# A change to a kernel

A Trainium2 kernel in raw Bass. Each change is traced through the code before it is run; then its result is given, and at the end why.

## The inputs

From the reference program:

~~~python
kernel_name = 'mk_vit_tower_d1_tok_img1024_r4_3bfeac'
~~~

The reference program's inputs, by name, type and shape:

~~~text
x: float32 [16, 4, 128, 256]
L0_tok_w1: float32 [32, 128]
L0_tok_b1: float32 [32]
L0_tok_w2: float32 [512, 32]
L0_tok_b2: float32 [512]
L0_attn_W_qkv: float32 [768, 256]
L0_attn_b_qkv: float32 [768]
L0_attn_W_o: float32 [256, 256]
L0_attn_b_o: float32 [256]
L0_ffn_gate_w: float32 [64, 256]
L0_ffn_gate_bias: float32 [64]
L0_ffn_eg_w: float32 [64, 128, 256]
L0_ffn_eu_w: float32 [64, 128, 256]
L0_ffn_ed_w: float32 [64, 256, 128]
L0_ffn_sg_w: float32 [256, 256]
L0_ffn_su_w: float32 [256, 256]
L0_ffn_sd_w: float32 [256, 256]
~~~

## The kernel

This version passes the check below. Parts that the changes do not touch are left out, as marked.

~~~python
import concourse.bass as bass
from concourse import mybir
from contextlib import ExitStack
F32 = mybir.dt.float32
BF16 = mybir.dt.bfloat16
I32 = mybir.dt.int32
ALU = mybir.AluOpType
ACT = mybir.ActivationFunctionType
AX = mybir.AxisListType.X
SP, PE, POOL = mybir.EngineType.SP, mybir.EngineType.PE, mybir.EngineType.Pool
SCALAR, VECTOR = mybir.EngineType.Activation, mybir.EngineType.DVE
P = 128
NB = 16
NG = 4
D = 256
KT = D // P
TOKENS = NB * P
# ... lines 18 to 21 left out
E, INTER, TOPK = 64, 128, 6
EG, TOPG = 8, 4
EPS = 1e-5
BIG = 3.0e38
# ... lines 26 to 29 left out
W_AT, TO_AT = D, D + 1
# ... lines 31 to 38 left out
NY = 4
NFIN = 6
NROW = 4
# ... lines 42 to 46 left out
C_AT = {}
for _name, _n in (("ident", P), ("tri", P), ("tri_t", P), ("pick", GH), ("before", P), ("half", 2), ("term", 3), ("ebase", E),
                  ("dest", NB * TOPK), ("spill", 1 + NY), ("upto", E), ("tile", NTAB)):
    C_AT[_name] = (_at, _n)
    _at += _n
C_COLS = _at
def wait(eng, sem, n):
    if not isinstance(n, int) or n > 0:
        eng.wait_ge(sem, n)
def build(nc, x, w1t, b1, w2t, b2, wqkv, bqkv, wo, bo, gate, gbias, sgu, sd, wexp, const, out):
    ds = bass.ds
    slots_dram = nc.dram_tensor("slot_rows", (SLOTS + DEAD * P, ROW), F32, kind="Internal").ap()
    y_dram = nc.dram_tensor("y_rows", (TOKENS * TOPK + NY * P, D), F32, kind="Internal").ap()
    with ExitStack() as ctx:
# ... lines 61 to 66 left out
        const_sb = sb("const_sb", [P, C_COLS])
        def c(name, rows=P):
            at, n = C_AT[name]
# ... lines 70 to 91 left out
        gate_sb = sb("gate_sb", [P, KT, E])
# ... lines 93 to 103 left out
        h_all = sb("h_all", [P, NB, D])
        st = sb("st", [P, 2, 6])
        mv = sb("mv", [P, 2, 2])
        rs = sb("rs", [P, 2, 2])
# ... lines 108 to 110 left out
        mrs = sb("mrs", [P, 2, 2])
# ... lines 112 to 120 left out
        shift_t = sb("shift_t", [P, P], BF16)
# ... lines 122 to 124 left out
        o_sb = sb("o_sb", [P, D])
        ont = sb("ont", [P, KT, P])
# ... lines 127 to 134 left out
        top8 = sb("top8", [P, 9])
        topr = sb("topr", [P, E + 2])
        tsum = sb("tsum", [P, 1])
        tinv = sb("tinv", [P, 2])
        sel_b = sb("sel_b", [P, 2, E], BF16)
        selsum = sb("selsum", [P, E + 1], BF16)
        key = sb("key", [P, E])
        key8 = sb("key8", [P, 8])
# ... lines 143 to 158 left out
        more_turns = sb("more_turns", [1, 1], I32)
# ... lines 160 to 163 left out
        early_rows = xring[:].rearrange("p (i k) n -> p i k n", k=TOPK)
        def row_of(img):
            n = img % NROW
            return row[:, n, :, :] if n < NROW - 2 else early_rows[:, n - NROW + 2, :, :]
# ... lines 168 to 170 left out
        x2t_all = x_sb[:].rearrange("p b g d -> p (b g) d")
        at = NB * D
        sth = flat[:, at:at + 2 * 2 * D].rearrange("p (m n) -> p m n", m=2)
        at += 2 * 2 * D
        sht = flat[:, at:at + 4 * 2 * D].rearrange("p (t m n) -> p t m n", t=2, m=2)
        at += 4 * 2 * D
        fin_sb = flat[:, at:at + NFIN * TOPK * D].rearrange("p (i k n) -> p i k n", k=TOPK, n=D)
# ... lines 178 to 181 left out
        psQ, psO, psA, psX, psC = ps[0:4], ps[4], ps[5], ps[6], ps[7]
# ... lines 183 to 185 left out
        def S(name):
            if name not in s:
                s[name] = sem(name)
            return s[name]
        weights_in = {name: S(f"{name}_in") for name in ("w1", "b1", "w2", "b2", "wqkv", "bqkv", "wo", "bo", "gbias",
                                                         "gate", "sgu", "sd")}
        const_in = S("const_in")
        x_in = [S(f"x_in{i}") for i in range(7)]
        for name in ("consts_ready", "sum_act", "sum_dve", "tok_chain", "tok_hid", "tok_tanh",
                     "tok_h", "bv_spread", "bv_projected", "bias_joined", "tok_w", "tok_shift", "tok_exp",
# ... lines 196 to 202 stand in the diff
                     "tab_ready", "xt_done", "xt_ready",
                     "up_done", "silu_done", "h_ready", "h_turned", "ht_ready", "down_done", "pads_zero", "pads_ready", "y_ready",
                     "fin_half", "fin_pair", "fin_ready"):
            S(name)
        scattered = [S(f"scattered{i}") for i in range(NROW)]
        padded = S("padded")
        w_in = [S(f"w_in{q}") for q in range(U)]
        xt_in = [S(f"xt_in{q}") for q in range(U)]
        y_out = [S(f"y_out{a}") for a in range(NY)]
        stored = S("stored")
        fin_in = [S(f"fin_in{j}") for j in range(NFIN)]
# ... lines 214 to 217 left out
        PARTS = ((0, 1), (1, 4), (4, 8), (8, 12), (12, NB))
        PART_AT = {0: 2, 3: 3, 7: 4}
        ACT_SUMS = {-3: (0, 1, 2), -1: (4, 5), 0: (8,), 1: (9,), 2: (10, 11), 3: (12,), 4: (13,), 5: (14,), 6: (15,)}
        DVE_SUMS = {-3: (3,), -1: (6, 7)}
        def part_at(part):
            bank, col = ((psA, 0), (psX, 0), (psC, 0), (psC, E), (psC, E))[part]
# ... lines 224 to 227 left out
        def has(b, lo=0, hi=NB - 1):
            return not isinstance(b, int) or lo <= b <= hi
# ... lines 230 to 252 left out
        def _(sp):
            def load_image(j):
                sp.dma_start(x_sb[:, j, :, :], x[j].rearrange("g c d -> c g d")).then_inc(x_in[j], 16)
            load_image(0)
            sp.dma_start(w1_sb[:], w1t).then_inc(weights_in["w1"], 16)
            sp.dma_start(b1_sb[:], b1).then_inc(weights_in["b1"], 16)
            sp.dma_start(w2_sb[:], w2t).then_inc(weights_in["w2"], 16)
            sp.dma_start(b2_sb[:], b2).then_inc(weights_in["b2"], 16)
            load_image(1)
            sp.dma_start(const_sb[:], const).then_inc(const_in, 16)
            load_image(2)
            load_image(3)
            sp.dma_start(wqkv_sb[:], wqkv).then_inc(weights_in["wqkv"], 16)
            sp.dma_start(bqkv_sb[:], bqkv).then_inc(weights_in["bqkv"], 16)
            sp.dma_start(wo_sb[:], wo).then_inc(weights_in["wo"], 16)
            sp.dma_start(bo_sb[:], bo.to_broadcast([P, D])).then_inc(weights_in["bo"], 16)
            for j in range(1, 4):
                sp.dma_start(x_sb[:, 4 * j:4 * j + 4, :, :].rearrange("p b g d -> p (b g) d"),
                             x[4 * j:4 * j + 4].rearrange("b g c d -> c (b g) d")).then_inc(x_in[3 + j], 16)
            sp.dma_start(gbias_sb[:], gbias.to_broadcast([P, E])).then_inc(weights_in["gbias"], 16)
            sp.dma_start(gate_sb[:], gate).then_inc(weights_in["gate"], 16)
            sp.dma_start(sgu_sb[:], sgu).then_inc(weights_in["sgu"], 16)
            sp.dma_start(sd_sb[:], sd).then_inc(weights_in["sd"], 16)
            sp.wait_ge(S("pads_ready"), 1)
            sp.dma_start(slots_dram[0:SLOTS, :].rearrange("(e r) n -> r e n", e=E)[0:P],
                         pads[:, 0:1, :].to_broadcast([P, E, ROW])).then_inc(padded, 16)
            for k in range(0, DEAD, NY):
                sp.dma_start(slots_dram[SLOTS + k * P:SLOTS + (k + NY) * P, :].rearrange("(a r) n -> r a n", a=NY),
                             pads[:, 1:1 + NY, :]).then_inc(padded, 16)
            sp.wait_ge(padded, 16 + 16 * (DEAD // NY))
            for n in range(NROW):
                sp.wait_ge(scattered[n], 16 * TOPK * NB // NROW)
            sp.wait_ge(S("tab_ready"), TABLES)
            def load_tile(t):
                u, uq = t + 1, (t + 1) % U
                at, slot, ex, fresh = loaded(tab_i[0:1, ds(u, 1), :].rearrange("p a b -> p (a b)"), SP,
                                             (SLOTS + (DEAD - 1) * P, RING - 1, E - 1, 1))
                wait(sp, S("down_done"), u - RING + 1)
                sp.dma_start(wring[:, ds(slot, 1), :], wexp[ds(ex, 1)].rearrange("a p d -> p a d"),
# ... lines 292 to 308 stand in the diff
            nc.gpsimd.memset(pads[:], 0.0).then_inc(S("pads_zero"), 1)
            pool.wait_ge(S("pads_zero"), 1)
            nc.gpsimd.tensor_copy(pads[:, :, TO_AT:TO_AT + 1].rearrange("p a o -> p (a o)").bitcast(I32),
                                  c("spill").bitcast(I32)).then_inc(S("pads_ready"), 1)
            def roots(lo, hi, n, to):
                nc.gpsimd.tensor_tensor(rs[:, to, lo:hi], rv[:, lo:hi], minus_half[:, lo:hi], ALU.pow).then_inc(
                    S("rooted"), 1)
                pool.wait_ge(S("rooted"), n)
                nc.gpsimd.tensor_tensor(mrs[:, to, lo:hi], nm[:, lo:hi], rs[:, to, lo:hi], ALU.mult).then_inc(
                    S("root_ready"), 1)
            nc.gpsimd.memset(minus_half[:], -0.5).then_inc(S("half_set"), 1)
            pool.wait_ge(S("half_set"), 1)
            for n in range(2):
                pool.wait_ge(S("var_ready"), 2 * n + 2)
                roots(n, n + 1, n + 1, 1)
            pool.wait_ge(S("bias_joined"), 1)
            def split(ins, n):
                ins.then_inc(S("bias_split"), 1)
                pool.wait_ge(S("bias_split"), n)
# ... lines 328 to 336 left out
            nc.gpsimd.tensor_tensor(bo_rows[:], bo_term[:, 0, :], bo_term[:, 2, :], ALU.add).then_inc(
                S("bias_rows"), 1)
            def step(b, par):
                e = b - 3
                def scatter(choices):
                    for k in choices:
                        nc.gpsimd.indirect_dma_start(
                            out=slots_dram,
                            out_offset=bass.IndirectOffsetOnAxis(ap=slot_ix[:, e % NROW, k:k + 1], axis=0),
# ... lines 346 to 359 stand in the diff
            image_loop(pool, step, -2, NB + 2)
            pool.wait_ge(S("tab_ready"), TABLES)
            def scatter_tile(t):
                q, a = t % U, t % NY
                pool.wait_ge(S("y_ready"), t + 1)
                wait(pool, y_out[a], 16 * (t // NY))
                pool.sem_inc(S("pool_step"), 1)
                nc.gpsimd.indirect_dma_start(
                    out=y_dram,
                    out_offset=bass.IndirectOffsetOnAxis(ap=xring[:, q, TO_AT:TO_AT + 1].bitcast(I32), axis=0),
                    in_=y[:, a, :], in_offset=None, bounds_check=TOKENS * TOPK + NY * P - 1,
# ... lines 371 to 373 left out
        def _(act):
            summed = [0]
            def sum_image(b):
                act.wait_ge(x_in[min(b, 3 + b // 4)], 16)
                if summed[0]:
                    act.wait_ge(S("sum_act"), summed[0])
                summed[0] += 1
                nc.scalar.activation(junk, x_sb[:, b, :, :].rearrange("p g d -> p (g d)"), ACT.Identity,
                                     accum_out=xsum[:, b:b + 1]).then_inc(S("sum_act"), 1)
            def mixing_tanh(part):
                lo, hi = PARTS[part]
                act.wait_ge(S("tok_hid"), 2 * part + 1)
                nc.scalar.activation(gel[:, 3, lo:hi], gel[:, 2, lo:hi], ACT.Tanh, scale=0.7978845608028654).then_inc(
                    S("tok_tanh"), 1)
            def mixing_exp(part):
                lo, hi = PARTS[part]
                act.wait_ge(S("tok_shift"), part + 1)
                nc.scalar.activation(wexpd[:, lo:hi, :], wshift[:, lo:hi, :], ACT.Exp).then_inc(S("tok_exp"), 1)
            sum_image(0)
            mixing_tanh(0)
            sum_image(1)
            mixing_exp(0)
            sum_image(2)
            def shared_silu(j):
                for m in range(2):
                    act.wait_ge(S("gu_done"), 4 * j + m + 1)
                    wait(act, S("sh_chain"), 2 * (j - 1) + m + 1)
                    nc.scalar.activation(sth[:, m, :], psG[m][:], ACT.Silu).then_inc(S("gu_silu"), 1)
            def step(b, par):
                a, v, cc, d, q = b + 2, b + 1, b - 1, b - 2, 1 - par
                if b == 1:
                    mixing_exp(2)
                def exp(g):
                    act.wait_ge(S("keyed_done"), b + 1)
                    wait(act, S("pv_done"), NGRP * (b - 1) + g + 1)
                    nc.scalar.activation(probt[:, g].rearrange("p a k -> p (a k)"), psQ[g][:], ACT.Exp).then_inc(
                        S("exp_done"), 1)
                def keys(m):
                    for half in range(2):
                        last = nc.scalar.activation(kpair[:, par, m, half, :], psA[:, (2 + m) * P:(3 + m) * P],
                                                    ACT.Identity, bias=bk_half[:, m, half:half + 1],
                                                    scale=c("half")[:, half:half + 1])
                    last.then_inc(S("k_ready"), 1)
# ... lines 417 to 454 stand in the diff
                if has(d):
# ... lines 456 to 465 stand in the diff
                    if b == -2:
                        act.wait_ge(S("qk_bias"), 2)
# ... lines 468 to 481 stand in the diff
                    shared_silu(0)
            image_loop(act, step, -2, NB + 1)
            act.wait_ge(S("tab_ready"), TABLES)
            nc.scalar.activation(silu[:, 0, :], silu[:, 1, :], ACT.Silu)
            def turned(v):
                act.wait_ge(S("h_turned"), v + 1)
                wait(act, S("down_done"), v - 1)
                nc.scalar.copy(ht[:, v % 2, :], ps[4 + v % 2][:, 0:P]).then_inc(S("ht_ready"), 1)
            def tile_step(t):
                u = t + 1
                act.wait_ge(S("xt_done"), u + 1)
                wait(act, S("up_done"), u - 1)
                nc.scalar.copy(xt[:, u % 2].rearrange("p a k -> p (a k)"), psT[u % 2][:, 0:D]).then_inc(
                    S("xt_ready"), 1)
                if t >= 0:
                    act.wait_ge(S("up_done"), t + 1)
                    wait(act, S("h_ready"), t - 1)
# ... lines 499 to 505 left out
            for b in range(NB):
                act.wait_ge(S("fin_ready"), b + 1)
                act.dma_start(out[b * P:(b + 1) * P, :], h_all[:, b, :]).then_inc(stored, 16)
            act.wait_ge(stored, 16 * NB)
        @block.vector
        def _(dve):
# ... lines 512 to 531 left out
            def sum_image(b):
                dve.wait_ge(x_in[min(b, 3 + b // 4)], 16)
                nc.vector.reduce_sum(xsum[:, b:b + 1], x_sb[:, b, :, :].rearrange("p g d -> p (g d)"),
                                     axis=AX).then_inc(S("sum_dve"), 1)
            def lk(ins):
                link(ins, "tok_chain", 0, tok)
            def hidden(part):
                lo, hi = PARTS[part]
                at = part_at(part)[0]
# ... lines 541 to 546 left out
                nc.vector.tensor_tensor(g[2], g[0], g[1], ALU.mult).then_inc(S("tok_hid"), 1)
# ... lines 548 to 553 left out
                nc.vector.tensor_copy(before_b[:], c("before"))
                nc.vector.tensor_copy(base_b[:], c("ebase"))
                nc.vector.tensor_copy(upto_b[:], c("upto", E)).then_inc(S("consts_ready"), 1)
            def gelu(part):
# ... lines 558 to 560 left out
                nc.vector.scalar_tensor_tensor(out=g[4], in0=g[3], scalar=1.0, in1=g[0],
                                               op0=ALU.add, op1=ALU.mult).then_inc(S("tok_hid"), 1)
            def shift(part):
                lo, hi = PARTS[part]
                n, at = hi - lo, part_at(part)[1]
# ... lines 566 to 571 left out
                nc.vector.tensor_tensor(wshift[:, lo:hi, :], wtok[:, lo:hi, :],
                                        wsm[:, 0, lo:hi].unsqueeze(2).to_broadcast([P, n, NG]),
                                        ALU.subtract).then_inc(S("tok_shift"), 1)
# ... lines 575 to 587 left out
            def image(t, img):
                return t[:, ds(img, 1), :].rearrange("p a d -> p (a d)")
            def mix(a, g):
                hb = image(h_all, a)
                xg = x_sb[:, ds(a, 1), g, :].rearrange("p a d -> p (a d)")
                wg = wtok[:, ds(a, 1), g:g + 1].rearrange("p a d -> p (a d)")
# ... lines 594 to 600 left out
            def apply(src, dst, which):
                return nc.vector.tensor_scalar(dst, src, mv[:, which, 0:1], rs[:, 1, which:which + 1],
                                               ALU.subtract, ALU.mult)
            def terms(lo, hi):
                nc.vector.tensor_scalar(rv[:, lo:hi], mv[:, lo:hi, 1], EPS, None, ALU.add).then_inc(S("var_ready"), 1)
                nc.vector.tensor_scalar(nm[:, lo:hi], mv[:, lo:hi, 0], -1.0, None, ALU.mult).then_inc(
                    S("var_ready"), 1)
            def nmax_of(b, half):
                dve.wait_ge(S("scores_done"), b + 1)
                two = slice(2 * half, 2 * half + 2)
                nc.vector.tensor_reduce(nmax[:, two, :], ps_low[:, two, :].rearrange("p g (a k) -> p g a k", a=GH),
                                        axis=AX, op=ALU.max, negate=True).then_inc(S("shift_parts"), 1)
            def shift_of(b, part):
                dve.wait_ge(S("shift_parts"), 3 * b + 2 + part)
                if part == 0:
                    wait(dve, S("shift_turned"), b)
# ... lines 617 to 620 left out
            o3 = psX[:].rearrange("p (h d) -> p h d", d=2 * HD)
            def den_of(cc):
                dve.wait_ge(S("ot_turned"), cc + 1)
                nc.vector.reciprocal(rden[:], o3[:, :, HD:HD + 1].rearrange("p h o -> p (h o)")).then_inc(
                    S("c2_chain"), 1)
            def normalise(cc):
                dve.wait_ge(S("c2_chain"), cc + 1)
                wait(dve, S("o_transposed"), cc)
                nc.vector.tensor_tensor(o_sb[:].rearrange("p (h d) -> p h d", d=HD), o3[:, :, 0:HD],
# ... lines 630 to 635 stand in the diff
                    dve.wait_ge(S("gate_tanh"), d + 1)
                    nc.vector.scalar_tensor_tensor(out=score[:], in0=gth[:], scalar=0.5, in1=gbias_half[:],
                                                   op0=ALU.mult, op1=ALU.add).then_inc(S("score_read"), 1)
                    return
# ... lines 640 to 646 stand in the diff
                if k == 1:
                    done(nc.vector.tensor_reduce(gmx[:, 0:EG], score[:].rearrange("p (g e) -> p g e", g=EG),
                                                 axis=AX, op=ALU.max))
                elif k == 2:
                    done(nc.vector.max(gmx8[:], gmx[:]))
                elif k == 3:
                    done(nc.vector.match_replace(gmr[:], gmx8[:], gmx[:], -BIG))
                elif k == 4:
                    done(nc.vector.tensor_scalar(gsel[:], gmr[:, 0:EG], -BIG, None, ALU.is_equal))
                elif k == 5:
                    done(nc.vector.tensor_tensor(mk[:, 0:E].rearrange("p (g e) -> p g e", g=EG),
                                                 score[:].rearrange("p (g e) -> p g e", g=EG),
                                                 gsel[:].unsqueeze(2).to_broadcast([P, EG, EG]), ALU.mult))
# ... lines 660 to 685 stand in the diff
                    dve.wait_ge(S("key_read"), d + 1)
                    nc.vector.max(key8[:], key[:]).then_inc(S("d_chain"), 1)
                elif k == 2:
                    dve.wait_ge(S("d_chain"), 1)
                    nc.vector.tensor_scalar(slot_ix[:, d % NROW, :], key8[:, 0:TOPK], 1.0, None, ALU.subtract)
                elif k == 3:
                    nc.vector.tensor_tensor(wjunk[:], key[:].unsqueeze(1).to_broadcast([P, TOPK, E]),
                                            key8[:, 0:TOPK].unsqueeze(2).to_broadcast([P, TOPK, E]),
                                            ALU.is_equal).then_inc(S("d_chain"), 1)
                elif k == 4:
                    dve.wait_ge(S("d_chain"), 2)
                    nc.vector.tensor_tensor(wjunk[:], wjunk[:], masked[:, q, 0:E].unsqueeze(1).to_broadcast([P, TOPK, E]),
                                            ALU.mult).then_inc(S("d_chain"), 1)
                elif k == 5:
                    dve.wait_ge(S("d_chain"), 3)
                    nc.vector.reduce_sum(wraw[:], wjunk[:], axis=AX).then_inc(S("d_chain"), 1)
                elif k == 6:
                    dve.wait_ge(S("d_chain"), 4)
                    nc.vector.tensor_scalar(row_of(d)[:, :, W_AT:W_AT + 1].rearrange("p k o -> p (k o)"), wraw[:],
                                            tinv[:, q:q + 1], None, ALU.mult).then_inc(S("row_ready"), 1)
            def shared_mul(j):
                for m in range(2):
                    dve.wait_ge(S("gu_silu"), 2 * j + m + 1)
                    dve.wait_ge(S("gu_done"), 4 * j + 3 + m)
                    wait(dve, S("shared_done"), 4 * (j - 1))
                    nc.vector.tensor_tensor(sht[:, j % 2, m, :], sth[:, m, :], psU[m][:], ALU.mult).then_inc(
                        S("sh_chain"), 1)
            def shared_out(j):
                for n in range(4):
                    hb = h_all[:, 4 * j + n, :]
                    dve.wait_ge(S("shared_done"), 4 * j + n + 1)
                    nc.vector.tensor_tensor(hb, hb, psD[n % 2][:, 0:D], ALU.add).then_inc(S("h2_ready"), 1)
            def step(b, par):
                a, v, cc, d, e, q = b + 3, b + 1, b - 1, b - 2, b - 3, 1 - par
# ... lines 720 to 724 left out
                lo, hi = 0 if has(a) else 1, 2 if has(cc) else 1
                ln = [0]
                def norm_step(ins):
                    ins.then_inc(S("ln_chain"), 1)
                    ln[0] += 1
                def aggregate():
                    at = ln[0]
                    dve.wait_ge(S("root_ready"), b + 3)
                    for w in range(lo, hi):
                        dve.wait_ge(S("ln_chain"), at)
                        norm_step(nc.vector.bn_aggr(mv[:, w, :], st[:, w, :]))
                def root_terms():
                    dve.wait_ge(S("ln_chain"), ln[0])
                    terms(lo, hi)
                def placed(k):
                    if has(e):
                        place(e, q, k)
                def routed(k):
                    if has(d):
                        route(d, par, k)
# ... lines 745 to 755 stand in the diff
                        hidden(PART_AT[b])
                    if b - 1 in PART_AT:
                        shift(PART_AT[b - 1])
                if has(cc):
                    normalise(cc)
                if has(b):
                    nmax_of(b, 1)
# ... lines 763 to 800 stand in the diff
                routed(7)
                if hi > lo:
                    root_terms()
                for k in range(8, ROUTE):
                    routed(k)
                if b in PART_AT:
                    gelu(PART_AT[b])
                if b > 1 and b - 1 in PART_AT:
                    weights(PART_AT[b - 1])
            def first_norm(n):
# ... lines 811 to 814 left out
                nc.vector.bn_stats(st[:, n, :], image(h_all, n)).then_inc(S("ln_chain"), 1)
                dve.wait_ge(S("ln_chain"), n + 1)
                nc.vector.bn_aggr(mv[:, n, :], st[:, n, :]).then_inc(S("first_stats"), 1)
                dve.wait_ge(S("first_stats"), n + 1)
                terms(n, n + 1)
            def first_apply(n):
                dve.wait_ge(S("root_ready"), n + 1)
                apply(image(h_all, n), xn[:, n, :], n).then_inc(S("ln1_done"), 1)
            first_norm(0)
            for img in DVE_SUMS[-3]:
                sum_image(img)
# ... lines 826 to 829 left out
            nc.vector.tensor_tensor(bk_half[:], bqkv_sb[:, 2:4].unsqueeze(2).to_broadcast([P, 2, 2]),
                                    c("half").unsqueeze(1).to_broadcast([P, 2, 2]), ALU.mult).then_inc(S("qk_bias"), 1)
            gelu(1)
            nc.vector.tensor_copy(bv_wide[:], bqkv_sb[:, 4:6].unsqueeze(2).to_broadcast([P, KT, P])).then_inc(
# ... lines 834 to 840 left out
            nc.vector.tensor_tensor(bo_sb[:], bo_sb[:], psC[:, 0:D], ALU.add).then_inc(S("bias_joined"), 1)
# ... lines 842 to 880 left out
            def weigh(v):
                a = v % NY
                dve.wait_ge(S("down_done"), v + 1)
                wait(dve, y_out[a], 16 * (v // NY))
                nc.vector.tensor_scalar(y[:, a, :], ps[6 + v % 2][:, 0:D], xring[:, v % U, W_AT:W_AT + 1], None,
                                        ALU.mult).then_inc(S("y_ready"), 1)
            def tile_step(t):
                dve.wait_ge(xt_in[t % U], 16 * (t // U) + 16)
                dve.wait_ge(S("silu_done"), t + 1)
                wait(dve, S("h_turned"), t - 1)
# ... lines 891 to 898 left out
            for b in range(NB + 2):
                if b in MUL_AT:
                    shared_mul(MUL_AT[b])
                if b < NB:
                    f = fin_sb[:, b % NFIN, :, :]
                    dve.wait_ge(fin_in[b % NFIN], 16 * (b // NFIN) + 16)
                    nc.vector.tensor_tensor(f[:, 0:3, :], f[:, 0:3, :], f[:, 3:6, :], ALU.add).then_inc(
                        S("fin_half"), 1)
                if b >= 2:
                    f = fin_sb[:, (b - 2) % NFIN, :, :]
                    dve.wait_ge(S("fin_pair"), 2 * (b - 2) + 2)
                    nc.vector.tensor_tensor(h_all[:, b - 2, :], f[:, 0, :], f[:, 2, :], ALU.add).then_inc(
# ... lines 911 to 923 left out
        def _(pe):
            def mm(*a, **k):
                return nc.tensor.matmul(*a, **k)
            def both(dst, lhs, rhs):
                for k in range(KT):
                    last = mm(dst, lhs(k), rhs(k), start=k == 0, stop=k == KT - 1)
                return last
            def mixing_in(part):
                lo, hi = PARTS[part]
                at = part_at(part)[0]
                pe.wait_ge(weights_in["w1"], 16)
                for name, sums in (("sum_act", ACT_SUMS), ("sum_dve", DVE_SUMS)):
                    pe.wait_ge(S(name), sum(img < hi for part_of in sums.values() for img in part_of))
                mm(at, w1_sb[:], xsum[:, lo:hi], start=True, stop=True).then_inc(S("tok_h"), 1)
            def mixing_out(part):
                lo, hi = PARTS[part]
                n, at = hi - lo, part_at(part)[1]
                pe.wait_ge(weights_in["w2"], 16)
                pe.wait_ge(S("tok_hid"), 2 * part + 2)
# ... lines 943 to 949 left out
            def shared_up(j, m):
                pe.wait_ge(S("x2t_ready"), 4 * j + 4)
# ... lines 952 to 954 left out
            def shared_down(j):
                pe.wait_ge(S("sh_chain"), 2 * j + 2)
                for n in range(4):
                    wait(pe, S("h2_ready"), 4 * j + n - 1)
# ... lines 959 to 965 left out
            def step(b, par):
                a, v, cc, d, e, q = b + 2, b + 1, b - 1, b - 2, b - 3, 1 - par
# ... lines 968 to 972 left out
                def scores():
                    pe.wait_ge(S("k_ready"), 2 * b + 2)
                    pe.wait_ge(S("q_ready"), 2 * b + 2)
                    wait(pe, S("exp_done"), NGRP * b)
                    for m in range(2):
                        for g in range(NGRP):
                            at = 32 * g
# ... lines 980 to 982 left out
                    for r in range(4):
                        for g in range(NGRP):
                            at, n = 32 * g, P - 32 * r
# ... lines 986 to 990 left out
                def turn_shift():
                    pe.wait_ge(S("shift_ready"), b + 1)
                    wait(pe, S("ot_ready"), b)
                    mm(psO[:, 0:P], shift_b[:].rearrange("p g n -> p (g n)"), ident_b[:], start=True,
                       stop=True).then_inc(S("shift_turned"), 1)
                def keyed():
                    pe.wait_ge(S("shift_copied"), b + 1)
                    for j in range(GH):
                        m, half = j // 2, j % 2
                        for g in range(NGRP):
                            at = 32 * g
                            mm(psQ[g][:, j * P:(j + 1) * P], kpair[at:at + 32, par, m, half, :],
                               qt[at:at + 32, par, m, :], start=j == 0, stop=False)
                    for j in range(GH):
                        for g in range(NGRP):
                            at = 32 * g
                            mm(psQ[g][:, j * P:(j + 1) * P], pick_b[at:at + 32, j, :], shift_t[at:at + 32, :],
                               start=False, stop=False)
                    for r in range(3, -1, -1):
                        for g in range(NGRP):
                            at, n = 32 * g, 32 * r + 32
                            last = mm(psQ[g][32 * r:32 * r + 32, :].rearrange("p (a k) -> p a k", a=GH)[:, :, 0:n],
                                      ident_b[at:at + 32, at:at + 32],
                                      tri_tb[at:at + 32, P - n:P].unsqueeze(1).to_broadcast([32, GH, n]),
                                      start=False, stop=True)
                    last.then_inc(S("keyed_done"), 1)
                def pv(g):
# ... lines 1018 to 1020 left out
                    for j in range(GH):
                        last = mm(psO[32 * j:32 * j + 32, g * P:(g + 1) * P], vaug[:, par, 2 * g + j % 2 + 8 * (j // 2), :],
                                  probt[:, g, j, :], start=True, stop=True)
                    last.then_inc(S("pv_done"), 1)
                def two(dst, src, done):
                    for k in range(KT):
                        last = nc.tensor.transpose(dst[:, k * P:(k + 1) * P], src[:, k * P:(k + 1) * P], ident)
                    last.then_inc(S(done), 1)
                def project():
                    for m in (2, 3, 0, 1):
                        last = both(psA[:, m * P:(m + 1) * P], lambda k: wqkv_sb[:, k, m * P:(m + 1) * P],
# ... lines 1032 to 1035 left out
                if has(cc):
                    pe.wait_ge(S("ot_ready"), cc + 1)
                    wait(pe, S("gate_tanh"), cc - 1)
                    for g in range(NGRP):
                        last = nc.tensor.transpose(psX[:, g * P:(g + 1) * P], ot_sb[:, g, :], ident)
                    last.then_inc(S("ot_turned"), 1)
                if has(e):
                    pe.wait_ge(S("sel_ready"), e + 1)
                    wait(pe, S("counted"), e)
                    if b in PART_AT:
                        mixing_in(PART_AT[b])
                    if b - 1 in PART_AT:
                        mixing_out(PART_AT[b - 1])
                    mm(psC[:, 0:E], before_b[:], sel_b[:, q, :], start=True, stop=False)
                    mm(psC[:, 0:E], ones_b[:], base_b[:], start=False, stop=False)
# ... lines 1051 to 1059 stand in the diff
                    two(psX, row_of(d)[:, 0, :], "x2_transposed")
                if has(a):
# ... lines 1062 to 1087 stand in the diff
                    if cc == 0:
                        pe.wait_ge(S("bias_rows"), 1)
                    mm(psC[:, D:2 * D], ones_b[:], bo_rows[:], start=True, stop=False)
# ... lines 1091 to 1096 stand in the diff
                    pe.wait_ge(S("xnt_ready"), a + 1)
                    project()
                shared_between(b, 2)
                if has(b):
                    for g in range(NGRP):
                        pv(g)
                shared_between(b, 3)
                if b == -2:
                    pe.wait_ge(S("bv_spread"), 1)
                    pe.wait_ge(weights_in["wo"], 16)
                    both(psC[:, 0:D], lambda k: bv_wide[:, k, :], lambda k: wo_sb[:, k, :]).then_inc(
# ... lines 1108 to 1110 left out
            image_loop(pe, step, -2, NB + 2)
            pe.wait_ge(S("counted"), NB)
            pe.wait_ge(S("key_read"), NB)
            mm(psX[0:E, 0:1], selsum[:, 0:E], ones_b[:, 0:1], start=True, stop=True)
            mm(psX[0:E, 1:2], selsum[:, 1:E + 1], ones_b[:, 0:1], start=True, stop=True)
            mm(psX[0:1, E:2 * E], ones_b[:, 0:1], selsum[:, 0:E], start=True, stop=True).then_inc(S("t_count"), 1)
            pe.wait_ge(S("t_rows"), 1)
            mm(psX[0:E, 0:1], upto_b[:], nt_b[:], start=True, stop=True).then_inc(S("t_cum"), 1)
            pe.wait_ge(S("t_rows"), 2)
            for k in range(3):
                mm(psX[0:1, k * NTAB:(k + 1) * NTAB], nt_f[:, k:k + 1], past[:], start=True, stop=True)
            mm(psC[0:1, 0:NTAB], nt_f[:, 3:4], past[:], start=True, stop=True).then_inc(S("t_past"), 1)
# ... lines 1123 to 1128 left out
            def turn_h(v):
                pe.wait_ge(S("h_ready"), v + 1)
                wait(pe, S("ht_ready"), v - 1)
                nc.tensor.transpose(ps[4 + v % 2][:, 0:P], hm[:, v % 2, :], ident).then_inc(S("h_turned"), 1)
            def down(v):
                pe.wait_ge(S("ht_ready"), v + 1)
                wait(pe, S("y_ready"), v - 1)
                mm(ps[6 + v % 2][:, 0:D], ht[:, v % 2, :], wring[:, ds(slots[v], 1), KT * 2 * INTER:WCOLS],
                   start=True, stop=True).then_inc(S("down_done"), 1)
            def tile_step(t):
                u, uq = t + 1, (t + 1) % U
                pe.wait_ge(xt_in[uq], 16 * (u // U) + 16)
                wait(pe, S("xt_ready"), u - 1)
# ... lines 1142 to 1150 left out
                wait(pe, S("h_ready"), t - 1)
                both(psS[t % 2][:, 0:2 * INTER], lambda k: xt[:, t % 2, k, :],
                     lambda k: wring[:, ds(slots[t], 1), k * 2 * INTER:(k + 1) * 2 * INTER]).then_inc(
# ... lines 1154 to 1166 left out
            def late_up(j, m):
# ... lines 1168 to 1172 left out
                both((psG + psU)[m][:], lambda k: sgu_sb[:, k, m * P:(m + 1) * P],
                     lambda k: x2t_all[:, 4 * j:4 * j + 4, k * P:(k + 1) * P]).then_inc(S("gu_done"), 1)
# ... lines 1175 to 1197 left out
def kernel(x, L0_tok_w1, L0_tok_b1, L0_tok_w2, L0_tok_b2, L0_attn_W_qkv, L0_attn_b_qkv, L0_attn_W_o, L0_attn_b_o,
# ... lines 1199 to 1207 left out
    def put(name, v):
        at, n = C_AT[name]
# ... lines 1210 to 1222 left out
    at = (np.arange(NB)[None, :, None] * P + p[:, None, None]) * TOPK + np.arange(TOPK)
# ... lines 1224 to 1253 left out
~~~

## The check

Each version is built for the chip and then run in the instruction-level simulator with its race detector on. The run must end, and the outputs must be finite and agree with the reference within bounds. A version can fail by a data race, a semaphore race, a deadlock, NaN or inf, wrong values, a read of memory that it has not written, or a refusal by the build. The simulator fills memory that was never written with NaN and refuses most reads of bytes that still belong to an earlier tile.

## Change 1, to the kernel above

~~~diff
--- before.py
+++ after.py
@@ -196,7 +196,7 @@
                      "mix_chain", "ln1_done", "xn_transposed", "xnt_ready", "qk_done", "q_ready", "k_ready",
                      "qk_bias", "v_done", "v_ready", "scores_done", "shift_parts", "shift_ready", "shift_turned",
                      "shift_copied", "keyed_done", "exp_done", "pv_done", "ot_ready", "ot_turned", "c2_chain", "o_ready",
-                     "o_transposed", "ont_ready", "bias_split", "bias_rows", "proj_done", "ln_chain", "x2_ready", "var_ready", "root_ready", "rooted", "first_stats", "half_set",
+                     "o_transposed", "ont_ready", "bias_split", "bias_rows", "proj_done", "ln_chain", "x2_ready", "var_ready", "root_ready", "rooted", "rows_ready", "first_stats", "half_set",
                      "x2_transposed", "x2t_ready", "gate_done", "gate_tanh", "g_chain", "score_read", "sel_ready",
                      "pos_done", "key_read", "d_chain", "pool_step", "gu_done", "gu_silu", "sh_chain", "counted",
                      "shared_done", "h2_ready", "row_ready", "t_chain", "t_count", "t_cum", "t_past", "t_rows",
@@ -292,17 +292,21 @@
                              cond=fresh).then_inc(w_in[uq], 16)
                 wait(sp, y_out[uq % NY], 16 * ((u - U) // NY + 1))
                 sp.dma_start(xring[:, uq, :], slots_dram[ds(at, P), :]).then_inc(xt_in[uq], 16)
+            def load_rows(b):
+                wait(sp, S("fin_ready"), b - NFIN + 1)
+                sp.dma_start(fin_sb[:, b % NFIN, :, :].rearrange("p k d -> p (k d)"),
+                             y_dram[b * P * TOPK:(b + 1) * P * TOPK, :].rearrange(
+                                 "(p k) d -> p (k d)", k=TOPK)).then_inc(fin_in[b % NFIN], 16)
             def drain(n):
                 sp.wait_ge(xt_in[n % U], 16 * (n // U + 1))
                 sp.wait_ge(w_in[n % U], 16 * (n // U + 1))
                 for a in range(NY):
                     sp.wait_ge(y_out[a], 16 * ((n - 1 - a) // NY + 1))
+                for b in range(NFIN):
+                    load_rows(b)
             tile_loop(sp, load_tile, -1, drain)
-            for b in range(NB):
-                wait(sp, S("fin_ready"), b - NFIN + 1)
-                sp.dma_start(fin_sb[:, b % NFIN, :, :].rearrange("p k d -> p (k d)"),
-                             y_dram[b * P * TOPK:(b + 1) * P * TOPK, :].rearrange(
-                                 "(p k) d -> p (k d)", k=TOPK)).then_inc(fin_in[b % NFIN], 16)
+            for b in range(NFIN, NB):
+                load_rows(b)
         @block.gpsimd
         def _(pool):
             pool.wait_ge(const_in, 16)
@@ -346,14 +350,16 @@
                             in_=row_of(e)[:, k, :], in_offset=None).then_inc(scattered[e % NROW], 16)
                 ahead = TAIL_AHEAD if b == NB else 0
                 if ahead:
+                    pool.wait_ge(S("rows_ready"), e + 1)
                     pool.wait_ge(S("row_ready"), e + 1)
                     scatter(range(ahead))
                 if -2 < b <= NB:
                     pool.wait_ge(S("var_ready"), 2 * b + 8)
                     wait(pool, S("ln1_done"), min(b + 2, NB))
-                    wait(pool, S("x2_ready"), b - 2)
+                    wait(pool, S("rows_ready"), b - 2)
                     roots(0 if has(b + 3) else 1, 2 if has(b - 1) else 1, b + 4, par)
                 if has(e):
+                    pool.wait_ge(S("rows_ready"), e + 1)
                     pool.wait_ge(S("row_ready"), e + 1)
                     pool.sem_inc(S("pool_step"), 1)
                     scatter(range(ahead, TOPK))
@@ -417,38 +423,41 @@
                 def queries(m):
                     nc.scalar.activation(qt[:, par, m, :], psA[:, m * P:(m + 1) * P], ACT.Identity,
                                          bias=bq_small[:, m:m + 1], scale=HD ** -0.5).then_inc(S("q_ready"), 1)
-                for img in ACT_SUMS.get(b, ()):
-                    sum_image(img)
-                if b > 1 and b - 1 in PART_AT:
-                    mixing_exp(PART_AT[b - 1])
+                if has(d):
+                    act.wait_ge(S("root_ready"), b + 3)
+                    wait(act, scattered[d % NROW], 16 * TOPK * (d // NROW))
+                    nc.scalar.activation(row_of(d)[:, 0, 0:D], h_all[:, d, :], ACT.Identity, bias=mrs[:, q, 1:2],
+                                         scale=rs[:, q, 1:2]).then_inc(S("x2_ready"), 1)
                 if has(a) and a >= 2:
                     act.wait_ge(S("root_ready"), b + 3)
                     wait(act, S("xn_transposed"), a - 1)
                     nc.scalar.activation(xn[:, par, :], h_all[:, a, :], ACT.Identity, bias=mrs[:, q, 0:1],
                                          scale=rs[:, q, 0:1]).then_inc(S("ln1_done"), 1)
-                if has(d):
-                    act.wait_ge(S("root_ready"), b + 3)
-                    wait(act, scattered[d % NROW], 16 * TOPK * (d // NROW))
-                    nc.scalar.activation(row_of(d)[:, :, 0:D], h_all[:, d, :].unsqueeze(1).to_broadcast([P, TOPK, D]),
-                                         ACT.Identity, bias=mrs[:, q, 1:2], scale=rs[:, q, 1:2]).then_inc(
-                        S("x2_ready"), 1)
+                for img in ACT_SUMS.get(b, ()):
+                    sum_image(img)
+                if b > 1 and b - 1 in PART_AT:
+                    mixing_exp(PART_AT[b - 1])
                 if has(v):
                     act.wait_ge(S("v_done"), v + 1)
                     wait(act, S("pv_done"), NGRP * (v - 1))
                     nc.scalar.copy(vaug[:, q, :, 0:HD], psA[:, 0:D].rearrange("p (h d) -> p h d", d=HD)).then_inc(
                         S("v_ready"), 1)
+                if has(cc):
+                    act.wait_ge(S("o_transposed"), cc + 1)
+                    wait(act, S("proj_done"), cc)
+                    nc.scalar.copy(ont[:].rearrange("p a k -> p (a k)"), psC[:, 0:D]).then_inc(S("ont_ready"), 1)
                 if has(d):
                     act.wait_ge(S("x2_transposed"), d + 1)
                     nc.scalar.copy(x2t_all[:, d, :], psX[:, 0:D]).then_inc(S("x2t_ready"), 1)
+                if has(b):
+                    act.wait_ge(S("shift_turned"), b + 1)
+                    wait(act, S("keyed_done"), b)
+                    nc.scalar.copy(shift_t[:], psO[:, 0:P]).then_inc(S("shift_copied"), 1)
                 if has(a):
                     act.wait_ge(S("xn_transposed"), a + 1)
                     wait(act, S("v_done"), a - 1)
                     nc.scalar.copy(xnt[:, par].rearrange("p a k -> p (a k)"), psA[:, 0:D]).then_inc(
                         S("xnt_ready"), 1)
-                if has(cc):
-                    act.wait_ge(S("o_transposed"), cc + 1)
-                    wait(act, S("proj_done"), cc)
-                    nc.scalar.copy(ont[:].rearrange("p a k -> p (a k)"), psC[:, 0:D]).then_inc(S("ont_ready"), 1)
                 if b == -2:
                     mixing_tanh(1)
                     mixing_exp(1)
@@ -456,10 +465,11 @@
                     act.wait_ge(S("gate_done"), d + 1)
                     wait(act, S("score_read"), d)
                     nc.scalar.activation(gth[:], psX[:, 0:E], ACT.Tanh, scale=0.5).then_inc(S("gate_tanh"), 1)
+                    nc.scalar.activation(row_of(d)[:, 1:TOPK, 0:D],
+                                         h_all[:, d, :].unsqueeze(1).to_broadcast([P, TOPK - 1, D]),
+                                         ACT.Identity, bias=mrs[:, q, 1:2], scale=rs[:, q, 1:2]).then_inc(
+                        S("rows_ready"), 1)
                 if has(b):
-                    act.wait_ge(S("shift_turned"), b + 1)
-                    wait(act, S("keyed_done"), b)
-                    nc.scalar.copy(shift_t[:], psO[:, 0:P]).then_inc(S("shift_copied"), 1)
                     for g in range(NGRP):
                         exp(g)
                 if has(a):
@@ -468,14 +478,13 @@
                     act.wait_ge(S("qk_done"), a + 1)
                     wait(act, S("keyed_done"), a - 1)
                     for m in range(2):
+                        queries(m)
+                    for m in range(2):
                         keys(m)
                 if has(b):
                     act.wait_ge(S("pv_done"), NGRP * (b + 1))
                     wait(act, S("ot_turned"), b)
                     nc.scalar.copy(ot_sb[:].rearrange("p a k -> p (a k)"), psO[:]).then_inc(S("ot_ready"), 1)
-                if has(a):
-                    for m in range(2):
-                        queries(m)
                 if b in PART_AT:
                     mixing_tanh(PART_AT[b])
                 if isinstance(b, int) and b == NB + 1:
@@ -630,6 +639,7 @@
                                         rden[:].unsqueeze(2).to_broadcast([P, HEADS, HD]), ALU.mult).then_inc(
                     S("o_ready"), 1)
             ROUTE = 11
+            NEEDS = {2: 1, 3: 2, 4: 3, 5: 4, 6: 5, 7: 6, 8: 6, 9: 7, 10: 8}
             def route(d, q, k):
                 if k == 0:
                     dve.sem_clear(S("g_chain"))
@@ -640,7 +650,7 @@
                 if k == 1:
                     dve.wait_ge(S("score_read"), d + 1)
                 else:
-                    dve.wait_ge(S("g_chain"), k - 1)
+                    dve.wait_ge(S("g_chain"), NEEDS[k])
                 mk = masked[:, q, :]
                 def done(ins):
                     ins.then_inc(S("g_chain"), 1)
@@ -660,26 +670,25 @@
                 elif k == 6:
                     done(nc.vector.max(top8[:, 0:8], mk))
                 elif k == 7:
+                    done(nc.vector.reduce_sum(tsum[:], top8[:, 2:9], axis=AX))
+                elif k == 8:
                     done(nc.vector.match_replace(topr[:], top8[:, 0:8], mk, -BIG))
-                elif k == 8:
-                    nc.vector.tensor_scalar(sel_b[:, q, :], topr[:, 0:E], -BIG, None, ALU.is_equal).then_inc(
-                        S("sel_ready"), 1)
-                    done(nc.vector.reduce_sum(tsum[:], top8[:, 2:9], axis=AX))
                 elif k == 9:
                     done(nc.vector.reciprocal(tinv[:, q:q + 1], tsum[:]))
                 elif k == 10:
-                    dve.wait_ge(S("x2_ready"), d + 1)
-                    at = C_AT["dest"][0]
-                    done(nc.vector.tensor_copy(
-                        row_of(d)[:, :, TO_AT:TO_AT + 1].rearrange("p k o -> p (k o)").bitcast(I32),
-                        const_sb[:, ds(at + TOPK * d, TOPK)].bitcast(I32)))
-                elif k == ROUTE:
-                    pass
+                    nc.vector.tensor_scalar(sel_b[:, q, :], topr[:, 0:E], -BIG, None, ALU.is_equal).then_inc(
+                        S("sel_ready"), 1)
+            def destinations(d):
+                dve.wait_ge(S("x2_ready"), d + 1)
+                at = C_AT["dest"][0]
+                nc.vector.tensor_copy(row_of(d)[:, :, TO_AT:TO_AT + 1].rearrange("p k o -> p (k o)").bitcast(I32),
+                                      const_sb[:, ds(at + TOPK * d, TOPK)].bitcast(I32))
             def place(d, q, k):
                 if k == 0:
                     dve.sem_clear(S("d_chain"))
                     dve.wait_ge(S("pos_done"), d + 1)
                     nc.vector.tensor_tensor(key[:], psC[:, 0:E], sel_b[:, q, :], ALU.mult).then_inc(S("key_read"), 1)
+                elif k == 7:
                     nc.vector.tensor_tensor(selsum[:, 0:E], selsum[:, 0:E], sel_b[:, q, :], ALU.add).then_inc(
                         S("counted"), 1)
                 elif k == 1:
@@ -745,11 +754,12 @@
                 def mixed(g):
                     if has(a):
                         mix(a, g)
+                mixed(0)
+                mixed(1)
                 if has(b):
                     nmax_of(b, 0)
                 if has(cc):
                     den_of(cc)
-                mixed(0)
                 placed(0)
                 if has(e):
                     if b in PART_AT:
@@ -763,38 +773,35 @@
                 placed(1)
                 if has(b):
                     shift_of(b, 0)
-                mixed(1)
-                if has(b):
                     shift_of(b, 1)
-                placed(2)
                 placed(3)
                 mixed(2)
-                routed(0)
+                placed(2)
                 placed(4)
-                routed(1)
                 mixed(3)
                 if b == -1:
                     for img in DVE_SUMS[-1]:
                         sum_image(img)
                 if b == 0:
                     hidden(2)
-                routed(2)
+                placed(5)
                 if hi > lo:
                     dve.sem_clear(S("ln_chain"))
-                placed(5)
-                routed(3)
                 if has(cc):
                     dve.wait_ge(S("proj_done"), cc + 1)
                     norm_step(nc.vector.tensor_tensor(image(h_all, cc), image(h_all, cc), psC[:, D:2 * D], ALU.add))
-                routed(4)
                 placed(6)
+                if has(d):
+                    destinations(d)
+                if has(cc):
+                    dve.wait_ge(S("ln_chain"), 1)
+                    norm_step(nc.vector.bn_stats(st[:, 1, :], image(h_all, cc)))
+                placed(7)
+                for k in range(0, 6):
+                    routed(k)
                 if has(a):
                     dve.wait_ge(S("mix_chain"), NG)
                     norm_step(nc.vector.bn_stats(st[:, 0, :], image(h_all, a)))
-                routed(5)
-                if has(cc):
-                    dve.wait_ge(S("ln_chain"), 1)
-                    norm_step(nc.vector.bn_stats(st[:, 1, :], image(h_all, cc)))
                 routed(6)
                 if hi > lo:
                     aggregate()
@@ -1051,9 +1058,18 @@
                     mm(psC[:, 0:E], ones_b[:], selsum[:, 0:E], start=False, stop=True).then_inc(S("pos_done"), 1)
                 shared_between(b, 0)
                 if has(v):
+                    pe.wait_ge(S("k_ready"), 2 * v + 2)
                     pe.wait_ge(S("q_ready"), 2 * v + 2)
                     both(psA[:, 0:D], lambda k: xnt[:, q, k, :], lambda k: wqkv_sb[:, k, 2 * D:3 * D]).then_inc(
                         S("v_done"), 1)
+                if has(cc):
+                    pe.wait_ge(S("o_ready"), cc + 1)
+                    wait(pe, S("key_read"), e + 1)
+                    if has(e) and b in PART_AT:
+                        pe.wait_ge(S("tok_hid"), 2 * PART_AT[b] + 1)
+                    if has(e) and b - 1 in PART_AT:
+                        pe.wait_ge(S("tok_shift"), PART_AT[b - 1] + 1)
+                    two(psC, o_sb, "o_transposed")
                 if has(d):
                     pe.wait_ge(S("x2_ready"), d + 1)
                     wait(pe, S("o_ready"), min(cc + 1, NB))
@@ -1062,26 +1078,12 @@
                     pe.wait_ge(S("ln1_done"), a + 1)
                     wait(pe, S("v_ready"), a)
                     two(psA, xn[:, par, :], "xn_transposed")
-                if has(cc):
-                    pe.wait_ge(S("o_ready"), cc + 1)
-                    wait(pe, S("key_read"), e + 1)
-                    if has(e) and b in PART_AT:
-                        pe.wait_ge(S("tok_hid"), 2 * PART_AT[b] + 1)
-                    if has(e) and b - 1 in PART_AT:
-                        pe.wait_ge(S("tok_shift"), PART_AT[b - 1] + 1)
-                    two(psC, o_sb, "o_transposed")
                 shared_between(b, 1)
                 if b == -2:
                     mixing_out(1)
                     pe.wait_ge(weights_in["wqkv"], 16)
                 if b == 0:
                     mixing_in(2)
-                if has(d):
-                    pe.wait_ge(S("x2t_ready"), d + 1)
-                    both(psX[:, 0:E], lambda k: x2t_all[:, d, k * P:(k + 1) * P], lambda k: gate_sb[:, k, :]).then_inc(
-                        S("gate_done"), 1)
-                if has(b):
-                    turn_shift()
                 if has(cc):
                     pe.wait_ge(S("ont_ready"), cc + 1)
                     wait(pe, S("x2_ready"), cc)
@@ -1091,6 +1093,12 @@
                     for k in range(KT):
                         last = mm(psC[:, D:2 * D], ont[:, k, :], wo_sb[:, k, :], start=False, stop=k == KT - 1)
                     last.then_inc(S("proj_done"), 1)
+                if has(b):
+                    turn_shift()
+                if has(d):
+                    pe.wait_ge(S("x2t_ready"), d + 1)
+                    both(psX[:, 0:E], lambda k: x2t_all[:, d, k * P:(k + 1) * P], lambda k: gate_sb[:, k, :]).then_inc(
+                        S("gate_done"), 1)
                 if has(b):
                     keyed()
                 if has(a):
~~~

### Trace

1. Hunks in order.
- Semaphore list: adds "rows_ready".
- SP: `load_rows(b)`. Trips 0..5 move into `drain`, trips 6..15 stay after `tile_loop`. Touches fin_sb, y_dram, fin_in.
- Pool: waits on rows_ready before scatters, and in place of x2_ready before `roots`.
- ACT: x2 is cut into row 0 (x2_ready) and rows 1..5 (rows_ready, after the gate tanh). Sums, ont, shift_t, xnt and queries/keys are reordered. Touches row_of, mrs, rs, psA, psC, psO, psX.
- DVE route: table NEEDS; k 7, 8 and 10 renumbered; `destinations` is its own function.
- DVE place: selsum moves to k == 7.
- DVE step: new order of mixed, placed and routed; `placed(3)` now precedes `placed(2)`.
- PE: v waits on k_ready as well; o_transposed, turn_shift and gate are moved.

2. SP. `drain` waits xt_in, w_in and all y_out[a] before `load_rows(b)` for b = 0..5, where `wait(sp, S("fin_ready"), b - NFIN + 1)` asks for at most 0, so no wait is emitted. b = 6 asks for fin_ready 1. Each fin_in slot receives 16 per load: b = 0 gives 16 and b = 6 gives 32, matching the DVE wait `16 * (b // NFIN) + 16`. The body of `tile_loop` is left out, so how often drain is emitted is not settled here. Nothing printed faults it.

3. Row split. At step b, ACT writes row_of(d)[:, 0] with x2_ready, after `wait(act, scattered[d % NROW], ...)`. It then writes rows 1..5 with rows_ready. Do the scatters outrun rows 1..5? Pool at step b has e = b-3 and waits rows_ready e+1, raised by ACT at step b-1, so they do not. Is mrs overwritten under the late read? ACT at step b-1 reads side q, which equals par of step b. `roots` at step b writes par after `wait(pool, S("rows_ready"), b - 2)`, and rows_ready b-2 belongs to d = b-3, the read of step b-1. That is ordered. At b = 16 it asks for 14, meaning image 13, which is right. The late read of h_all[d] ends before the first shared Silu, since `shared_silu(0)` follows it in the ACT queue at b = 17 and h_all is only added to after that chain.

4. Can the reordering deadlock? One middle trip, b = 5.
- PE: v, then o_transposed (needs o_ready 5 and key_read 3), x2_transposed, xn_transposed, projection (ont_ready 5), turn_shift, gate, keyed.
- ACT: x2, ln1_done, v_ready, ont, x2t, shift_copied, xnt, tanh.
- ont needs o_transposed, already issued on PE. shift_copied needs shift_turned, which comes after the projection, and that needs ont, with its `x2_ready` count already waited for by the x2 transposes.
- DVE reaches shift_of(b, 1) before its proj_done wait, so shift_ready does not depend on the projection.
- This trip's xnt copy is needed within the trip only by project(), after keyed.
- Pool's rows_ready wait refers to the previous trip.

No cycle appears.

5. PSUM at the moved places. psC[:, 0:D] is overwritten by the o transposes after `wait(pe, S("key_read"), e + 1)` and the tok_hid / tok_shift waits, which moved with it. psA queries: v on PE now waits both k_ready and q_ready at 2v+2, so both readers are done. psO: turn_shift still waits ot_ready b. psX: the gate matmul waits x2t_ready d+1, the copy that empties the transposes.

6. Route counts. `done` fires for k = 1..9, so value n means k = n finished. k = 7 reads top8 and needs 6. k = 8 needs top8: 6. k = 9 reads tsum: 7. k = 10 reads topr: 8. NEEDS gives exactly these.

7. `destinations` has no increment. Its bytes are scattered one trip later, behind row_ready, raised by a later instruction of the in-order DVE queue, as slot_ix also is. x2_ready d+1 comes after the scattered wait, so the old scatter is finished. ACT's late row write covers columns 0:D only, disjoint from W_AT and TO_AT.

8. Place k == 7: selsum adds sel_b[:, q]. Pos_done was waited at k == 0, so PE's read of selsum is over. PE waits `counted` e before the next read. Route writes sel_b[par], the other side.

9. Place order is now 0, 1, 3, 2, 4, 5, 6, 7. Who orders key8 for k == 3? The writer is `nc.vector.max(key8[:], key[:]).then_inc(S("d_chain"), 1)` at k == 1. The reader at k == 3 takes `key8[:, 0:TOPK].unsqueeze(2)` and contains no wait of its own. Formerly `placed(2)`, with `dve.wait_ge(S("d_chain"), 1)`, stood in front of it. Now that wait comes after k == 3.

10. Does anything between stand in? For b = 5 the sequence is placed(1), shift_of(5, 0), shift_of(5, 1), placed(3). shift_of(b, 1) waits shift_parts 3b+3 = 18. nmax_of supplies two per trip; the third presumably comes from part 0, whose lines are left out. If so, that completion lies after the max in the same queue and covers key8. Middle trips may therefore be safe.

11. Tail trips. At b = 16, has(b) is false and e = 13, so `placed` still runs. nmax_of and shift_of are both skipped. Between `placed(1)` and `placed(3)` the code holds only `if has(b):`, so the max and the is_equal compare are neighbours with no wait between them. b = 17 (e = 14) and b = 18 (e = 15) are the same. The key_read wait at k == 1 covers key, not key8.

12. Does VectorE order this by itself? The Trainium skill's VectorE page says the DRAIN does not make a same-engine read-after-write safe: without a semaphore or an intervening DVE op the next one can read stale values. Here neither exists, and the bytes are the 8-wide tail output of the preceding op. In-order issue on the DVE queue does not make the compare wait until the max has completed. Nothing orders the pair.

13. The other d_chain counts hold. k = 3 makes it 2, placed(2) waits 1 and placed(4) waits 2, all increments from one queue, so there is no semaphore race. placed(2) itself still reads key8 behind a wait.

14. Weighing. Order, PSUM reuse and the rows_ready split close on printed lines. The key8 read at k == 3 in trips b = 16..18 is unordered on every schedule, and no deadlock precedes it. A race detector would be expected to report key8, before any value comparison. The forecast is a data race between the max into key8 and the is_equal that reads it.

Verdict before the run: it fails with a data race (chance of passing: 5 in 100).

### Result

The version failed with a data race.

~~~text
RaceCondition: Single-core race (core 0)
READ(key8) without proper synchronization with prior op WRITE(key8) which is DVE instruction #633, but this READ is only synchronized with DVE instructions through #631.
Prior Instruction I-10859 : DVE Max wait:S[key_read]>=14 out=[dt.float32@key8_set:[[8, 128], [1, 8]]] in=[dt.float32@key_set:[[64, 128], [1, 64]]]  update:S[d_chain]++1
Current Instruction I-10860 : DVE TensorTensor out=[dt.float32@wjunk_set:[[384, 128], [1, 384]]] in=[dt.float32@key_set:[[64, 128], [0, 6], [1, 64]], dt.float32@key8_set:[[8, 128], [1, 6], [0, 64]]] op=AluOpType.is_equal  update:S[d_chain]++1
~~~

## Trying a fix

Steps 9 to 11 found this. Prior I-10859 is the `key8` max, DVE #633, waiting `key_read` >= 14, so e = 13 and b = 16; current I-10860 is the k == 3 `is_equal`, synchronized only through #631. That compare gets its own `d_chain` wait for 1.

~~~diff
--- before.py
+++ after.py
@@ -699,4 +699,5 @@
                     nc.vector.tensor_scalar(slot_ix[:, d % NROW, :], key8[:, 0:TOPK], 1.0, None, ALU.subtract)
                 elif k == 3:
+                    dve.wait_ge(S("d_chain"), 1)
                     nc.vector.tensor_tensor(wjunk[:], key[:].unsqueeze(1).to_broadcast([P, TOPK, E]),
                                             key8[:, 0:TOPK].unsqueeze(2).to_broadcast([P, TOPK, E]),
~~~

The max at k == 1 raises `d_chain` to 1, so the compare reads finished `key8` in every trip. The compare's own increment to 2 now follows the one counted, so the later wait for 1 at k == 2 is safe, and k == 4 to 6 keep their counts 2, 3 and 4. No deadlock arises, since the producer is earlier in the same queue. The remaining risk is a fault in the tail or in the loads moved into `drain`, hidden until now. Chance of passing: 86 in 100.

The patched version passed the check.

The run confirms that the race is gone, and the check finds no further fault in the tail trips or in the loads moved into `drain`; the patched version was not run on a chip. The added wait cures the fault. It gives up only the issue of the compare before the max is done, and keeps every part of the change. Putting `placed(2)` back in front of `placed(3)` would be another place, at the price of the new order.

## Why change 1 failed

The deciding rule is on the Trainium skill's VectorE page: the DRAIN does not make a same-engine read-after-write safe, and without a semaphore or an intervening VectorE instruction the reader can get stale values. Before the change, the wait in `placed(2)` stood ahead of the compare in the same queue and protected it as well. A chip would be at risk too (not run).

The trace in hindsight. The forecast was right, by the right cause. Steps 9 and 11 decided it: the wait left behind `placed(3)`, then the tail trips where nothing stands between the two instructions. The report falls in the first of the three trips that step 11 lists. Step 10 rested on left-out lines of `shift_of` for the third `shift_parts` increment; the run is consistent with it, since no earlier trip was reported. Step 2 left the body of `tile_loop` open. The patched version keeps that code and the `rows_ready` split, and the check finds no fault there.

To carry over. When steps of a same-engine VectorE chain are reordered, check that a wait covering its producer still stands ahead of each reader, in the reader's own step or earlier in the queue, and retrace the boundary trips where guarded instructions between the two drop out.
